# A change to a kernel

A Trainium2 kernel in raw Bass. Each change is traced through the code before it is run; then its result is given, and at the end why.

## The inputs

From the reference program:

~~~python
kernel_name = 'mk_flamingo_gated_d2_seqx_r8_573f72'
~~~

The reference program's inputs, by name, type and shape:

~~~text
x: float32 [8, 128, 512]
ctx_4096: float32 [8, 128, 512]
mask_BxSxS2_bk0: bool [8, 128, 128]
g_xattn: float32 [2]
g_ffn: float32 [2]
L0_xattn_position_bias: float32 [32, 128, 128]
L0_xattn_ln_weight: float32 [512]
L0_xattn_w_q: float32 [4096, 512]
L0_xattn_w_k: float32 [4096, 512]
L0_xattn_w_v: float32 [4096, 512]
L0_xattn_w_out: float32 [512, 4096]
L0_ffn_qweight: int32 [64, 512]
L0_ffn_qzeros: int32 [4, 64]
L0_ffn_scales: float32 [4, 512]
L0_ffn_bias: float32 [512]
L1_xattn_Wq_w: float32 [512, 512]
L1_xattn_Wq_b: float32 [512]
L1_xattn_Wk_w: float32 [512, 512]
L1_xattn_Wk_b: float32 [512]
L1_xattn_fn_w: float32 [512]
L1_xattn_qn_w: float32 [512]
L1_xattn_kn_w: float32 [512]
L1_ffn_base_W: float32 [512, 512]
L1_ffn_base_b: float32 [512]
L1_ffn_router_W: float32 [15, 512]
L1_ffn_router_b: float32 [15]
L1_ffn_A: float32 [8, 16, 512]
L1_ffn_B: float32 [8, 512, 16]
L1_ffn_expert_map: int32 [15]
~~~

## The kernel

This version passes the check below. Parts that the changes do not touch are left out, as marked.

~~~python
from contextlib import ExitStack
import concourse.bass as bass
from concourse import mybir
import numpy as np
P = 128
B = 8
D = 512
KC = D // P
TOK = B * P
HEADS = 32
GH = 4
GROUPS = HEADS // GH
NEXP = 8
RANK = 16
ER = NEXP * RANK
ROUT = 2 * NEXP - 1
RAW = 256
# ... lines 18 to 25 left out
UNITS = (["k0a", "k0b"] + [f"v{b}" for b in range(B)] + ["q0a", "q0b"]
# ... lines 27 to 31 left out
DVE_UNITS = [u for u in UNITS if u[0] in "op"]
PASSES = ((0, 0), (0, 1), (1, 0))
def build(nc, a, out):
# ... lines 35 to 37 left out
    def place(name, shape, dt):
        size = int(np.prod(shape[1:])) * (1 if dt == u8 else 4)
        t = nc.alloc_sbuf_tensor_at(name, shape, dt, offset=cursor[0])
        cursor[0] += -(-size // 64) * 64
        assert cursor[0] <= nc.sbuf_usable_end, (name, cursor[0])
        return t
# ... lines 44 to 47 left out
    tg = place("tg", [P, 4], fp32)
# ... lines 49 to 87 left out
    cs = place("cs", [P, B, D], fp32)
    wt_a = place("wt_a", [P, 2, KC, D], fp32r)
    wt_f = place("wt_f", [P, 2, KC, D], fp32r)
    kt1_at = cursor[0]
    kt1 = place("kt1", [P, B, KC, P], fp32)
# ... lines 93 to 101 left out
    bkr = place("bkr", [P, D], fp32)
# ... lines 103 to 105 left out
    consts = place("consts", [P, ROUT * ROUT + NEXP], fp32)
    assert cursor[0] <= after_qk
    cursor[0] = after_qk
    wt_q = place("wt_q", [P, 2, KC, D], fp32r)
    tmp = place("tmp", [P, B, D], fp32)
    HB = B // 2
    tt = place("tt", [P, HB, 2, KC, P], fp32r)
    qt1 = place("qt1", [P, B, KC, P], fp32)
    qf = qt1[:, :, :, :].rearrange("p u c t -> p u (c t)")
    wra = place("wra", [P, 2, KC, RAW], fp32r)
    rows = place("rows", [P, 3, D], fp32)
    R_FFN, R_BQ, R_BASE = range(3)
    emap = place("emap", [P, ROUT], fp32)
    onehot = place("onehot", [P, NEXP, ROUT], fp32)
    pr1 = place("pr1", [P, B, P], fp32)
    pt1 = place("pt1", [P, B, P], fp32)
    cmp = place("cmp", [P, 2, HB, ROUT, ROUT], fp32)
    wexp = place("wexp", [P, HB, NEXP, ROUT], fp32)
    wsum = place("wsum", [P, B, NEXP], fp32)
# ... lines 125 to 132 stand in the diff
        def sem(name):
            return ctx.enter_context(nc.semaphore(name))
        s_const = sem("const_in")
        s_cin = [sem(f"ctx_in{q}") for q in range(4)]
        s_xin = [sem(f"x_in{q}") for q in range(2)]
        s_min = sem("mask_in")
# ... lines 139 to 159 left out
        s_dev = sem("dve_emptied")
        s_s = sem("scores_done")
        s_sadd = sem("scores_read")
        s_smax = sem("scores_max")
        s_nmax = sem("negmax_done")
        s_exp = sem("exp_done")
# ... lines 166 to 172 left out
        s_out = sem("stored")
        ahead = SLOTS // 2
        npairs = GROUPS * NCH // 2
        ix = {c: i for i, c in enumerate(CHUNKS)}
        un = {u: i for i, u in enumerate(UNITS)}
        ax = {u: i for i, u in enumerate(ACT_UNITS)}
# ... lines 179 to 185 stand in the diff
        S = {n: sem(f"t_{n}") for n in names}
        s_cl = [sem(f"t_ctx_in{q}") for q in range(4)]
        s_xl = [sem(f"t_x_in{q}") for q in range(2)]
        s_rk, s_rf, s_rq, s_rbase, s_rra, s_rest = (sem(f"t_raw_{n}") for n in ("key", "ffn", "query", "base", "ra", "rest"))
        s_fnw = sem("t_fnw_in")
        s_early = sem("t_early_in")
        s_wh = sem("t_weights_hi")
        s_wl = sem("t_weights_lo")
        s_wf = sem("t_ffn_weights")
        W_KEY, W_FFN, W_QRY, W_BASE, W_RA = (KC * n for n in range(5))
        s_prep = sem("t_dve_prep")
        last_proj = GROUPS * NUNIT + un[f"q{GH - 1}b"] + 1
        last_unit = (GROUPS + 1) * NUNIT
        HALVES = [range(0, HB), range(HB, B)]
        part = lambda q: slice(q * HB, q * HB + HB)
        def wchunk(n, c):
            if n == W_RA:
                raw = stage[:, 0:2, :].rearrange("p a (b n) -> p (a b) n", b=2)[:, c, :]
                return raw, wra[:, 0, c, :], wra[:, 1, c, :]
# ... lines 205 to 207 left out
        with nc.Block() as block:
            @block.sync
            def _(sp):
# ... lines 211 to 227 left out
                for j in range(NCH // 2 - ahead):
                    sp.wait_ge(s_wlo, (GROUPS - 1) * NCH + 2 * j + 2)
                    load((GROUPS - 1) * (NCH // 2) + j + ahead, j % ahead)
                sp.wait_ge(s_unit, last_proj)
                for q in range(4):
                    sp.dma_start(cs[:, 2 * q:2 * q + 2, :], a["ctx"][:, 2 * q:2 * q + 2, :]).then_inc(s_cl[q], 16)
                    if q == 0:
                        sp.dma_start(fnw[:, :], a["fnw"].partition_broadcast(P)).then_inc(s_fnw, 16)
                    if q == 1:
                        sp.wait_ge(s_wlo, GROUPS * NCH)
# ... lines 238 to 241 left out
                sp.dma_start(bkr[:, :], a["bk"].partition_broadcast(P)).then_inc(s_early, 16)
                sp.dma_start(rb[:, :], a["rb"].partition_broadcast(P)).then_inc(s_early, 16)
                sp.dma_start(emap_i[:, :], a["emap"].partition_broadcast(P)).then_inc(s_early, 16)
                sp.dma_start(consts[:, :], a["consts"].partition_broadcast(P)).then_inc(s_early, 16)
                sp.dma_start(wbm[:, :], a["w_bm"]).then_inc(s_early, 16)
                sp.wait_ge(s_unit, last_unit)
                sp.dma_start(rows[:, :, :], a["rows"].partition_broadcast(P)).then_inc(s_rest, 16)
                for q in range(2):
                    sp.dma_start(tmp[:, part(q), :], a["x"][:, part(q), :]).then_inc(s_xl[q], 16)
                sp.wait_ge(s_wl, W_KEY + KC)
                sp.dma_start(stage[:, 0:KC, :], a["w_qry"]).then_inc(s_rq, 16)
                sp.wait_ge(s_wl, W_FFN + KC)
                sp.dma_start(stage[:, KC:2 * KC, :], a["w_base"]).then_inc(s_rbase, 16)
                sp.wait_ge(s_wl, W_QRY + KC)
# ... lines 256 to 261 left out
            def _(pool):
# ... lines 263 to 301 left out
                pool.tensor_scalar(kms[:, :], kss[:, :], 1.0 / D, EPS_RMS1, ALU.mult, ALU.add).then_inc(s_g, 1)
# ... lines 303 to 310 left out
                def w_split_lo(n):
                    for c in range(KC):
                        raw, hi, lo = wchunk(n, c)
                        pool.wait_ge(s_wh, n + c + 1)
                        pool.tensor_tensor(lo, raw, hi.bitcast(fp32), ALU.subtract).then_inc(s_wl, 1)
                def add_row(q, row, xn, done):
                    pool.wait_ge(S["rows"], 2)
                    for u in HALVES[q]:
                        pool.wait_ge(S[xn], u + 1)
                        pool.tensor_tensor(acc[:, u, :], acc[:, u, :], rows[:, row, :], ALU.add).then_inc(S[done], 1)
                def half_root(q, sig, dst, src, done):
                    pool.wait_ge(S[sig], q + 1)
                    pool.tensor_tensor(dst[:, part(q)], src[:, part(q)], mhalf[:, 0:HB], ALU.pow).then_inc(S[done], 1)
                pool.wait_ge(s_fnw, 16)
                w_split_lo(W_KEY)
# ... lines 326 to 345 stand in the diff
                for q in range(2):
                    add_row(q, R_BASE, "xn2", "rsb")
            @block.scalar
            def _(act):
                act.dma_start(ident[:, :], a["ident"]).then_inc(s_const, 16)
                act.dma_start(gates[:, :], a["gates"].partition_broadcast(P)).then_inc(s_const, 16)
                act.dma_start(cols[:, :, :], a["cols"]).then_inc(s_const, 16)
                act.wait_ge(s_const, 48)
                act.activation(tg[:, :], gates[:, :], ACT.Tanh).then_inc(s_a, 1)
                for b in range(B):
                    act.wait_ge(s_cT, b + 1)
                    act.activation(ct[:, 0, :, b * P:(b + 1) * P], bank[b][:, :].rearrange("p (c t) -> p c t", c=KC),
                                   ACT.Copy).then_inc(s_chi, 1)
                for b in range(B):
                    if b >= 2:
                        act.wait_ge(s_css, b - 1)
                    act.activation(kt[:, half(b % 2)], craw[:, b, :], ACT.Square,
                                   accum_out=kss[:, b:b + 1]).then_inc(s_css, 1)
                def w_hi(g, c):
# ... lines 365 to 374 left out
                    act.activation(hi, stage[:, i % SLOTS, :], ACT.Copy).then_inc(s_whi, 1)
                def empty(g, u):
# ... lines 377 to 382 left out
                    act.activation(dst, bank[i % RING][:, :], ACT.Copy).then_inc(s_aev, 1)
                def exps(g, h):
                    for s in range(2):
                        act.wait_ge(s_nmax, g * 2 * GH + 2 * h + s + 1)
                        for b in range(4 * s, 4 * s + 4):
                            act.activation(prob[:, b, :], prob[:, b, :], ACT.Exp, bias=nmax[:, b:b + 1],
                                           accum_out=esum[:, b:b + 1]).then_inc(s_exp, 1)
                def ao_hi(g, h):
                    for s in range(2):
                        act.wait_ge(s_pv, g * 2 * GH + 2 * h + s + 1)
                        act.activation(ao[:, h, 0, half(s)], bank[6 + s][:, :], ACT.Copy).then_inc(s_aohi, 1)
                def x_hi(b):
                    act.wait_ge(s_xT, b + 1)
                    for c in range(KC):
                        act.activation(xt[:, 0, c, b * P:(b + 1) * P], bank[4 + b % 4][:, c * P:(c + 1) * P],
                                       ACT.Copy, scale=cols[:, 0, c:c + 1]).then_inc(s_xhi, 1)
# ... lines 399 to 431 left out
                def w_split_hi(n, c, ready, count):
                    raw, hi, lo = wchunk(n, c)
                    act.wait_ge(ready, count)
                    act.activation(hi, raw, ACT.Copy).then_inc(s_wh, 1)
                def split_hi(u, t, used, done):
                    act.wait_ge(S[t], u + 1)
                    if used:
                        act.wait_ge(S[used], (u - HB if u >= HB else u + HB) + 1)
                    act.activation(tt[:, u % HB, 0, :, :], bank[u][:, :].rearrange("p (c t) -> p c t", c=KC),
                                   ACT.Copy).then_inc(S[done], 1)
                def squares(u, sig, src, junk, dst, done):
                    act.wait_ge(S[sig], u + 1)
                    act.activation(junk, src, ACT.Square, accum_out=dst[:, u:u + 1]).then_inc(S[done], 1)
                def normed(u, n):
                    act.wait_ge(S[f"nr{n}"], u + 1 if n == 2 else u // HB + 1)
                    dst, src = tmp[:, u, :], acc[:, u, :]
                    if n == 0:
                        dst, src = dst.rearrange("p (s r) -> p r s", s=8), src.rearrange("p (r s) -> p r s", s=8)
                    act.activation(dst, src, ACT.Identity, bias=nmr[:, u:u + 1],
                                   scale=rs1[:, u:u + 1]).then_inc(S[f"xn{n}"], 1)
                def weighted(u, t, dst, col, done):
                    act.wait_ge(S[t], u + 1)
                    for c in range(KC):
                        ins = act.activation(dst[:, u, c, :], bank[u][:, c * P:(c + 1) * P], ACT.Copy,
                                             scale=cols[:, col, c:c + 1])
                    ins.then_inc(S[done], 1)
                for c in range(KC):
                    if c == 0:
                        act.wait_ge(s_unit, last_proj)
                    w_split_hi(W_KEY, c, s_rk, 16)
                for u in range(B):
                    if u % 2 == 0:
                        act.wait_ge(s_cl[u // 2], 16)
                    act.activation(cs[:, u, :], cs[:, u, :], ACT.Copy, scale=krr[:, u:u + 1]).then_inc(S["k_sc"], 1)
                act.wait_ge(s_unit, last_unit)
                for u in HALVES[0]:
                    split_hi(u, "k_T", None, "k_hi")
                w_split_hi(W_FFN, 0, s_wf, 1)
# ... lines 470 to 524 stand in the diff
                        act.wait_ge(S["o_mm"], u - HB + 1)
                    else:
                        act.wait_ge(S["q_mm"], u + HB + 1)
                    act.activation(tt[:, u % HB, 0, :, :], bank[u][:, :].rearrange("p (c t) -> p c t", c=KC),
                                   ACT.Copy).then_inc(S["hi2"], 1)
                def router_exp(q):
                    act.wait_ge(S["router"], 10 * q + 3)
                    act.activation(rt[:, 1, part(q), :], rt[:, 0, part(q), :], ACT.Exp).then_inc(S["lg_exp"], 1)
                def hw_out(u):
                    act.wait_ge(S["hw_T"], u + 1)
                    act.activation(pt1[:, u, :], bank[(u + HB) % B][:, 0:P], ACT.Copy).then_inc(S["hw_out"], 1)
                for u in HALVES[0]:
                    normed(u, 2)
# ... lines 538 to 540 left out
                for u in HALVES[0]:
                    ra_out(u)
# ... lines 543 to 555 left out
            def _(dve):
                dve.sem_inc(s_dev, len(DVE_UNITS))
# ... lines 558 to 573 left out
                dve.tensor_tensor(msq[:, :], rstd[:, :], rstd[:, :], ALU.mult).then_inc(s_d, 1)
                dve.wait_ge(s_d, 2 * B + 2)
                dve.tensor_tensor(rscale[:, :], msq[:, :], mv[:, :, 1], ALU.mult).then_inc(s_mf, 1)
                dve.wait_ge(s_mf, 1)
                dve.tensor_scalar(msq[:, :], rscale[:, :], EPS_RMS0, None, ALU.add).then_inc(s_d, 1)
                for b in range(B):
                    dve.tensor_scalar(acc[:, b, :], xraw[:, b, :], mv[:, b, 0:1], rstd[:, b:b + 1],
                                      ALU.subtract, ALU.mult).then_inc(s_h, 1)
                dve.wait_ge(s_g, 3)
                for b in range(B):
                    dve.wait_ge(s_h, b + 1)
                    dve.tensor_scalar(xraw[:, b, :], acc[:, b, :], rrms[:, b:b + 1], None, ALU.mult).then_inc(s_xr, 1)
# ... lines 586 to 588 left out
                dve.tensor_scalar(maskneg[:, :, :], maskf[:, :, :], 1.0, -MASKED, ALU.subtract, ALU.mult).then_inc(s_mneg, 1)
                dve.tensor_reduce(anykey[:, :], maskf[:, :, :], AX, ALU.max).then_inc(s_mf, 1)
                for b in range(B):
                    dve.wait_ge(s_xhi, b * KC + KC)
                    for c in range(KC):
                        dve.scalar_tensor_tensor(out=xt[:, 1, c, b * P:(b + 1) * P], in0=bank[4 + b % 4][:, c * P:(c + 1) * P],
                                                 scalar=cols[:, 0, c:c + 1],
                                                 in1=xt[:, 0, c, b * P:(b + 1) * P].bitcast(fp32),
                                                 op0=ALU.mult, op1=ALU.subtract).then_inc(s_xlo, 1)
                dve.wait_ge(s_mf, 3)
                def softmax_in(g, h):
                    n = g * 2 * GH + 2 * h
                    dve.wait_ge(s_bm, g * GH + h + 1)
                    for s in range(2):
# ... lines 603 to 609 left out
                        dve.tensor_scalar(nmax[:, bs], rinv[:, bs], -1.0, None, ALU.mult).then_inc(s_nmax, 1)
                def softmax_out(g, h, s):
                    n = g * 2 * GH + 2 * h + s
                    bs = slice(4 * s, 4 * s + 4)
                    dve.wait_ge(s_exp, g * B * GH + h * B + 4 * s + 4)
                    dve.reciprocal(rinv[:, bs], esum[:, bs]).then_inc(s_rinv, 1)
                    dve.wait_ge(s_rinv, 2 * n + 1)
                    dve.tensor_tensor(rinv[:, bs], rinv[:, bs], anykey[:, bs], ALU.mult).then_inc(s_rinv, 1)
                    dve.wait_ge(s_rinv, 2 * n + 2)
                    dve.tensor_tensor(prob[:, bs, :], prob[:, bs, :],
                                      rinv[:, bs].unsqueeze(2).to_broadcast([P, 4, P]), ALU.mult).then_inc(s_p, 1)
                def pt_out(g, h):
                    for s in range(2):
                        dve.wait_ge(s_pt, g * 2 * GH + 2 * h + s + 1)
                        dve.tensor_copy(pt[:, 4 * s:4 * s + 4, :],
                                        bank[6 + s][:, :].rearrange("p (b k) -> p b k", b=4)).then_inc(s_pte, 1)
# ... lines 626 to 630 left out
                def add_out(g, u):
                    i, b = un[u], int(u[1])
                    dve.wait_ge(s_unit, g * NUNIT + NUNIT + i + 1)
                    dve.wait_ge(s_dev, g * len(DVE_UNITS) + len(DVE_UNITS) + dx[u] - 7)
                    dve.tensor_tensor(acc[:, b, :], acc[:, b, :], bank[i % RING][:, :], ALU.add).then_inc(s_dev, 1)
# ... lines 636 to 656 left out
                def mean_square(q, sig, src, dst, done):
                    dve.wait_ge(S[sig], (q + 1) * HB)
                    dve.tensor_scalar(dst[:, part(q)], src[:, part(q)], 1.0 / D, EPS_RMS1, ALU.mult, ALU.add).then_inc(S[done], 1)
                def x_stats(u, n, x):
                    dve.wait_ge(S[x], u + 1)
                    dve.bn_stats(st1[:, u, :], acc[:, u, :]).then_inc(S[f"bn{n}"], 1)
                    dve.wait_ge(S[f"bn{n}"], u + 1)
                    dve.bn_aggr(mv1[:, u, :], st1[:, u, :]).then_inc(S[f"ag{n}"], 1)
                def variances(q, n):
                    dve.wait_ge(S[f"ag{n}"], (q + 1) * HB)
                    dve.tensor_scalar(ve1[:, part(q)], mv1[:, part(q), 1], EPS_LN, None, ALU.add).then_inc(S[f"ve{n}"], 1)
                def offsets(q, n):
                    dve.wait_ge(S[f"rs{n}"], q + 1)
                    dve.scalar_tensor_tensor(out=nmr[:, part(q)], in0=mv1[:, part(q), 0], scalar=-1.0, in1=rs1[:, part(q)],
                                             op0=ALU.mult, op1=ALU.mult).then_inc(S[f"nr{n}"], 1)
                def offset(u):
                    dve.wait_ge(S["rs2"], u + 1)
                    dve.scalar_tensor_tensor(out=nmr[:, u:u + 1], in0=mv1[:, u, 0:1], scalar=-1.0, in1=rs1[:, u:u + 1],
                                             op0=ALU.mult, op1=ALU.mult).then_inc(S["nr2"], 1)
                def split_lo(u, hi, done):
                    dve.wait_ge(S[hi], u + 1)
                    dve.tensor_tensor(tt[:, u % HB, 1, :, :], bank[u][:, :].rearrange("p (c t) -> p c t", c=KC),
                                      tt[:, u % HB, 0, :, :].bitcast(fp32), ALU.subtract).then_inc(S[done], 1)
                def biased(u, sig, row, dst, done):
                    dve.wait_ge(S[sig], u + 1)
                    dve.tensor_tensor(dst, bank[u][:, :], row, ALU.add).then_inc(S[done], 1)
                def gated(u, sig, scalar, done):
                    dve.wait_ge(S[sig], u + 1)
                    dve.scalar_tensor_tensor(out=acc[:, u, :], in0=bank[u][:, :], scalar=scalar, in1=acc[:, u, :],
                                             op0=ALU.mult, op1=ALU.add).then_inc(S[done], 1)
                def x1(u):
                    dve.wait_ge(s_xl[u // HB], 16)
                    dve.scalar_tensor_tensor(out=acc[:, u, :], in0=acc[:, u, :], scalar=tg[:, 0:1], in1=tmp[:, u, :],
                                             op0=ALU.mult, op1=ALU.add).then_inc(S["x1"], 1)
                def dequant(c):
                    if c:
                        dve.wait_ge(s_wf, c)
                    for h in range(2):
                        ps = slice(h * 64, h * 64 + 64)
                        dve.tensor_scalar(wint[ps, :], qw[ps, :], 4 * (2 * c + h), 15,
                                          ALU.logical_shift_right, ALU.bitwise_and).then_inc(s_prep, 1)
                    dve.wait_ge(s_prep, 9 + 3 * c + 2)
                    dve.tensor_tensor(stage[:, KC + c, :], wint[:, :], zint[:, :], ALU.subtract).then_inc(s_prep, 1)
                    dve.wait_ge(s_prep, 9 + 3 * c + 3)
                    dve.tensor_tensor(stage[:, KC + c, :], stage[:, KC + c, :], scl[:, :], ALU.mult).then_inc(s_wf, 1)
                dve.wait_ge(s_rf, 48)
                for s in range(8):
                    dve.tensor_scalar(zint[:, :].rearrange("p (j s) -> p j s", s=8)[:, :, s], zq[:, :], 4 * s, 15,
                                      ALU.logical_shift_right, ALU.bitwise_and).then_inc(s_prep, 1)
# ... lines 706 to 788 stand in the diff
                    dve.tensor_scalar(ri1[:, part(q)], ri1[:, part(q)], tg[:, 1:2], None, ALU.mult).then_inc(S["s_rg"], 1)
                    dve.wait_ge(S["s_rg"], q + 1)
                    for u in HALVES[q]:
                        gated(u, "pv", ri1[:, u:u + 1], "x3")
# ... lines 793 to 800 stand in the diff
                dve.tensor_tensor(onehot[:, :, :], emap[:, :].unsqueeze(1).to_broadcast([P, NEXP, ROUT]),
                                  consts[:, ROUT * ROUT:].unsqueeze(2).to_broadcast([P, NEXP, ROUT]), ALU.is_equal).then_inc(s_prep, 1)
                dve.wait_ge(s_prep, 23)
                dve.tensor_scalar(onehot[:, :, :], onehot[:, :, :], LORA_SCALE, None, ALU.mult).then_inc(s_prep, 1)
                dve.wait_ge(s_prep, 24)
                tri = consts[:, 0:ROUT * ROUT].rearrange("p (n m) -> p n m", n=ROUT).unsqueeze(1).to_broadcast([P, HB, ROUT, ROUT])
                def router(q):
                    us = part(q)
                    lg, ex, pk, rank = (rt[:, i, us, :] for i in range(4))
                    bc = [P, HB, ROUT]
                    pm = ex.unsqueeze(2).to_broadcast([P, HB, ROUT, ROUT])
                    pn = ex.unsqueeze(3).to_broadcast([P, HB, ROUT, ROUT])
# ... lines 813 to 816 left out
                    dve.wait_ge(S["ra_out"], (q + 1) * HB)
                    then(1, dve.tensor_tensor(lg, qf[:, us, ER:ER + ROUT], rb[:, :].unsqueeze(1).to_broadcast(bc), ALU.add))
                    then(2, dve.tensor_reduce(nm1[:, us], lg, AX, ALU.max))
                    then(3, dve.tensor_tensor(lg, lg, nm1[:, us].unsqueeze(2).to_broadcast(bc), ALU.subtract))
                    dve.wait_ge(S["lg_exp"], q + 1)
                    then(4, dve.tensor_reduce(es1[:, us], ex, AX, ALU.add))
                    then(5, dve.reciprocal(ri1[:, us], es1[:, us]))
                    then(6, dve.tensor_tensor(ex, ex, ri1[:, us].unsqueeze(2).to_broadcast(bc), ALU.mult))
# ... lines 825 to 827 left out
                    dve.tensor_tensor(cmp[:, 1], cmp[:, 1], tri, ALU.mult).then_inc(S["gt"], 1)
# ... lines 829 to 831 left out
                    then(7, dve.tensor_reduce(rank, cmp[:, 0], AX, ALU.add))
                    then(8, dve.scalar_tensor_tensor(out=pk, in0=rank, scalar=float(NEXP), in1=ex, op0=ALU.is_lt, op1=ALU.mult))
                    then(9, dve.tensor_tensor(wexp[:, :], onehot[:, :, :].unsqueeze(1).to_broadcast([P, HB, NEXP, ROUT]),
                                              pk.unsqueeze(2).to_broadcast([P, HB, NEXP, ROUT]), ALU.mult))
                    then(10, dve.tensor_reduce(wsum[:, us, :], wexp[:, :], AX, ALU.add))
                    for u in HALVES[q]:
# ... lines 838 to 845 stand in the diff
                router(1)
                for u in range(B):
                    dve.wait_ge(S["rsb"], u + 1)
                    gated(u, "o_mm2", tg[:, 3:4], "x4")
            @block.tensor
            def _(pe):
                pe.sem_inc(s_unit, NUNIT)
                pe.wait_ge(s_const, 48)
                for b in range(B):
                    if b % 2 == 0:
                        pe.wait_ge(s_cin[b // 2], 16)
                    for c in range(KC):
                        mm = pe.transpose(bank[b][:, c * P:(c + 1) * P], craw[:, b, c * P:(c + 1) * P], ident[:, :])
# ... lines 859 to 867 left out
                def bank_free(g, u):
                    i = un[u]
                    before = UNITS[i - RING]
                    if before in dx:
                        n = dx[before] + 1 + (len(DVE_UNITS) if i >= RING else 0)
                        pe.wait_ge(s_dev, g * len(DVE_UNITS) + n)
# ... lines 874 to 898 left out
                def scores(g, h):
                    pe.wait_ge(s_aev, g * len(ACT_UNITS) + ax[f"q{h}b"] + 1)
                    for s in range(2):
                        pe.wait_ge(s_sadd, g * 2 * GH + 2 * h + s + 1)
                        for b in range(4 * s, 4 * s + 4):
                            mm = pe.matmul(bank[4 + s][:, (b - 4 * s) * P:(b - 4 * s + 1) * P],
                                           qt[:, b * P:(b + 1) * P], kt[:, b * P:(b + 1) * P], start=True, stop=True)
                        mm.then_inc(s_s, 1)
# ... lines 907 to 966 left out
                with pe.Fori(1, GROUPS) as g:
                    group(g, False)
                def transpose(us, waits, src, done, n=KC, to=lambda u: u):
                    for u in us:
                        for w in waits:
                            pe.wait_ge(S[w], u + 1)
                        for c in range(n):
                            mm = pe.transpose(bank[to(u)][:, c * P:(c + 1) * P], src[:, u, c * P:(c + 1) * P], ident[:, :])
                        mm.then_inc(S[done], 1)
                def product(u, lo, w, n, done, to, last=True):
                    pe.wait_ge(S[lo], u + 1)
                    for c in range(KC):
                        for i, j in PASSES:
                            mm = pe.matmul(bank[to][:, 0:n], tt[:, u % HB, i, c, :], w[:, j, c, :],
# ... lines 981 to 1029 stand in the diff
                pe.wait_ge(S["ra_out"], B)
                def experts(u):
                    pe.wait_ge(S["hw_out"], u + 1)
                    pe.matmul(bank[u][:, :], pt1[:, u, :], wbm[:, :], start=False, stop=True).then_inc(S["o_mm2"], 1)
                transpose(HALVES[0], ["hw"], tmp, "hw_T", n=1, to=lambda u: HB + u)
                for u in HALVES[0]:
                    experts(u)
                for u in HALVES[1]:
                    pe.wait_ge(S["hw_out"], u - HB + 1)
                    product(u, "lo2", wt_a, D, "o_mm", u, last=False)
                pe.wait_ge(S["x4"], HB)
                transpose(HALVES[1], ["hw"], tmp, "hw_T", n=1, to=lambda u: u - HB)
# ... lines 1042 to 1093 left out
~~~

## The check

Each version is built for the chip and then run in the instruction-level simulator with its race detector on. The run must end, and the outputs must be finite and agree with the reference within bounds. A version can fail by a data race, a semaphore race, a deadlock, NaN or inf, wrong values, a read of memory that it has not written, or a refusal by the build. The simulator fills memory that was never written with NaN and refuses most reads of bytes that still belong to an earlier tile. The race detector takes semaphore waits and drains, with what follows from them, as order. Queue order serves between TensorE's matmuls and transposes, except in the row-tile case below; on another engine it does not order a compute instruction's write after an earlier compute instruction's read, whatever the distance. It also counts as data races, when nothing orders them, two engines on one PSUM bank and 32-partition quadrant, reads included; two matmuls from different row tiles of one tiling mode into one bank and quadrant; and two Pool instructions in which different Q7 cores both read or both write the same 16 partitions, the cores being counted from each operand's start partition. A wait on an engine's compute instruction covers its earlier compute instructions. Most reads of SBUF or PSUM bytes last written under another tensor's name are refused, padding included.

## Change 1, to the kernel above

~~~diff
--- before.py
+++ after.py
@@ -125,8 +125,8 @@
     rt = place("rt", [P, 4, B, ROUT], fp32)
     st1 = place("st1", [P, B, 6], fp32)
     mv1 = place("mv1", [P, B, 2], fp32)
-    k2ss, k2ms, k2rr, ve1, rs1, nmr, qss, qms, qrr, nm1, es1, ri1 = (
-        place(n, [P, B], fp32) for n in ("k2ss", "k2ms", "k2rr", "ve1", "rs1", "nmr", "qss", "qms", "qrr", "nm1", "es1", "ri1"))
+    k2ss, k2ms, k2rr, ve1, rs1, nmr, qss, qms, qrr, qsc, nm1, es1, ri1 = (
+        place(n, [P, B], fp32) for n in ("k2ss", "k2ms", "k2rr", "ve1", "rs1", "nmr", "qss", "qms", "qrr", "qsc", "nm1", "es1", "ri1"))
     ctx = ExitStack()
     with ctx:
         bank = [ctx.enter_context(nc.psum_tensor(f"bank{i}", [P, D], fp32)) for i in range(8)]
@@ -179,7 +179,7 @@
         dx = {u: i for i, u in enumerate(DVE_UNITS)}
         half = lambda s: slice(s * 512, s * 512 + 512)
         names = ["k_sc", "k_fn", "k_T", "k_hi", "k_lo", "k_mm", "k_b", "k2_ss", "k2_ms", "k2_rr",
-                 "k_n", "k_T2", "k_out", "x1", "y0", "x2", "q_mm", "q_b", "q_ss", "q_ms", "q_rr", "q_n", "q_T",
+                 "k_n", "k_T2", "k_out", "x1", "y0", "x2", "q_mm", "q_b", "q_ss", "q_ms", "q_rr", "s_scale", "q_T",
                  "q_outa", "q_outd", "s_mm", "s_max", "s_neg", "s_exp", "s_ri", "s_rg", "p_T", "p_out", "pv", "x3",
                  "ra", "ra_out", "lg_exp", "router", "hw", "hw_T", "hw_out", "o_mm", "x4", "rows", "rsf", "rsb", "gt", "o_mm2"]
         names += [f"{n}{i}" for i in range(3) for n in ("bn", "ag", "ve", "rs", "nr", "xn", "T", "hi", "lo")]
@@ -326,20 +326,20 @@
                 for u in range(B):
                     pool.wait_ge(S["k_sc"], u + 1)
                     pool.tensor_tensor(cs[:, u, :], cs[:, u, :], fnw[:, :], ALU.mult).then_inc(S["k_fn"], 1)
+                half_root(0, "ve0", rs1, ve1, "rs0")
                 w_split_lo(W_FFN)
-                for q in range(2):
-                    half_root(q, "ve0", rs1, ve1, "rs0")
+                half_root(1, "ve0", rs1, ve1, "rs0")
+                half_root(0, "k2_ms", k2rr, k2ms, "k2_rr")
+                add_row(0, R_FFN, "xn0", "rsf")
+                half_root(1, "k2_ms", k2rr, k2ms, "k2_rr")
+                half_root(0, "ve1", rs1, ve1, "rs1")
+                add_row(1, R_FFN, "xn0", "rsf")
                 w_split_lo(W_QRY)
-                for q in range(2):
-                    add_row(q, R_FFN, "xn0", "rsf")
-                for q in range(2):
-                    half_root(q, "k2_ms", k2rr, k2ms, "k2_rr")
-                half_root(0, "ve1", rs1, ve1, "rs1")
                 half_root(1, "ve1", rs1, ve1, "rs1")
                 w_split_lo(W_BASE)
+                half_root(0, "q_ms", qrr, qms, "q_rr")
                 w_split_lo(W_RA)
-                for q in range(2):
-                    half_root(q, "q_ms", qrr, qms, "q_rr")
+                half_root(1, "q_ms", qrr, qms, "q_rr")
                 for u in range(B):
                     pool.wait_ge(S["ve2"], u + 1)
                     pool.tensor_tensor(rs1[:, u:u + 1], ve1[:, u:u + 1], mhalf[:, 0:1], ALU.pow).then_inc(S["rs2"], 1)
@@ -470,55 +470,70 @@
                 w_split_hi(W_FFN, 1, s_wf, 2)
                 split_hi(4, "k_T", "k_mm", "k_hi")
                 split_hi(5, "k_T", "k_mm", "k_hi")
-                w_split_hi(W_FFN, 2, s_wf, 3)
                 split_hi(6, "k_T", "k_mm", "k_hi")
                 split_hi(7, "k_T", "k_mm", "k_hi")
+                for u in HALVES[0]:
+                    normed(u, 0)
+                w_split_hi(W_FFN, 2, s_wf, 3)
                 w_split_hi(W_FFN, 3, s_wf, 4)
-                for q in range(2):
-                    for u in HALVES[q]:
-                        normed(u, 0)
-                    if q == 0:
-                        for u in HALVES[0]:
-                            split_hi(u, "T0", "k_mm", "hi0")
-                    for u in HALVES[q]:
-                        squares(u, "k_b", qf[:, u, :], kt1[:, u, :, :].rearrange("p c t -> p (c t)"), k2ss, "k2_ss")
+                for u in HALVES[0]:
+                    split_hi(u, "T0", "k_mm", "hi0")
+                for u in HALVES[1]:
+                    normed(u, 0)
+                for u in range(B):
+                    squares(u, "k_b", qf[:, u, :], kt1[:, u, :, :].rearrange("p c t -> p (c t)"), k2ss, "k2_ss")
+                for u in HALVES[1]:
+                    split_hi(u, "T0", "y0", "hi0")
                 for c in range(KC):
                     w_split_hi(W_QRY, c, s_rq, 16)
-                for u in HALVES[1]:
-                    split_hi(u, "T0", "y0", "hi0")
+                for u in HALVES[0]:
+                    normed(u, 1)
+                for u in HALVES[0]:
+                    weighted(u, "k_T2", kt1, 2, "k_out")
                 for c in range(KC):
                     if c == 0:
                         act.wait_ge(S["k_mm"], B)
                     w_split_hi(W_BASE, c, s_rbase, 16)
                 for u in HALVES[0]:
+                    split_hi(u, "T1", "y0", "hi1")
+                for u in HALVES[1]:
+                    weighted(u, "k_T2", kt1, 2, "k_out")
+                for u in HALVES[1]:
                     normed(u, 1)
-                for u in range(B):
-                    weighted(u, "k_T2", kt1, 2, "k_out")
-                for u in HALVES[0]:
-                    split_hi(u, "T1", "y0", "hi1")
-                for u in HALVES[1]:
-                    normed(u, 1)
-                for u in HALVES[0]:
-                    squares(u, "q_b", tmp[:, u, :], qf[:, u, :], qss, "q_ss")
-                for u in HALVES[1]:
-                    split_hi(u, "T1", "q_mm", "hi1")
+                def queries_squares(u):
+                    if u:
+                        act.wait_ge(S["q_ss"], u)
+                    squares(u, "q_b", tmp[:, u, :], pt1[:, HB:B, :].rearrange("p u t -> p (u t)"), qss, "q_ss")
+                for u in HALVES[0]:
+                    queries_squares(u)
+                split_hi(4, "T1", "q_mm", "hi1")
+                split_hi(5, "T1", "q_mm", "hi1")
+                weighted(0, "q_T", qt1, 1, "q_outa")
+                weighted(2, "q_T", qt1, 1, "q_outa")
+                split_hi(6, "T1", "q_mm", "hi1")
+                split_hi(7, "T1", "q_mm", "hi1")
                 for c in range(KC):
                     w_split_hi(W_RA, c, s_rra, 16)
-                for u in HALVES[1]:
-                    squares(u, "q_b", tmp[:, u, :], qf[:, u, :], qss, "q_ss")
-                for u in range(0, B, 2):
-                    weighted(u, "q_T", qt1, 1, "q_outa")
-                for q in range(2):
+                def scores_exp(q):
                     for u in HALVES[q]:
                         act.wait_ge(S["s_neg"], q + 1)
                         act.activation(pr1[:, u, :], bank[u][:, 0:P], ACT.Exp, bias=nm1[:, u:u + 1],
-                                       scale=float(D) ** -0.5, accum_out=es1[:, u:u + 1]).then_inc(S["s_exp"], 1)
-                for u in range(B):
-                    act.wait_ge(S["p_T"], u + 1)
-                    act.activation(pt1[:, u, :], bank[u][:, 0:P], ACT.Copy).then_inc(S["p_out"], 1)
+                                       scale=qsc[:, u:u + 1], accum_out=es1[:, u:u + 1]).then_inc(S["s_exp"], 1)
+                def probs_out(q):
+                    for u in HALVES[q]:
+                        act.wait_ge(S["p_T"], u + 1)
+                        act.activation(pt1[:, u, :], bank[u][:, 0:P], ACT.Copy).then_inc(S["p_out"], 1)
+                scores_exp(0)
+                for u in HALVES[1]:
+                    queries_squares(u)
+                probs_out(0)
+                weighted(4, "q_T", qt1, 1, "q_outa")
+                weighted(6, "q_T", qt1, 1, "q_outa")
+                scores_exp(1)
+                probs_out(1)
                 def ra_out(u):
                     act.wait_ge(S["ra"], u + 1)
-                    act.activation(qf[:, u, 0:ER + ROUT], bank[HB + u % HB][:, 0:ER + ROUT], ACT.Copy).then_inc(S["ra_out"], 1)
+                    act.activation(qf[:, u, 0:ER + ROUT], bank[u][:, 0:ER + ROUT], ACT.Copy).then_inc(S["ra_out"], 1)
                 def split_hi2(u):
                     act.wait_ge(S["T2"], u + 1)
                     if u >= HB:
@@ -706,83 +721,89 @@
                 dve.wait_ge(s_prep, 8)
                 dve.tensor_scalar(zint[:, :], zint[:, :], 1, None, ALU.add).then_inc(s_prep, 1)
                 dve.wait_ge(s_prep, 9)
-                for u in HALVES[0]:
-                    split_lo(u, "k_hi", "k_lo")
-                dequant(0)
-                dequant(1)
-                split_lo(4, "k_hi", "k_lo")
-                split_lo(5, "k_hi", "k_lo")
-                dequant(2)
-                split_lo(6, "k_hi", "k_lo")
-                split_lo(7, "k_hi", "k_lo")
-                dequant(3)
-                dve.wait_ge(s_rest, 16)
-                for row, g in ((R_FFN, 2), (R_BASE, 3)):
-                    dve.tensor_scalar(rows[:, row, :], rows[:, row, :], tg[:, g:g + 1], None, ALU.mult).then_inc(S["rows"], 1)
-                dve.wait_ge(s_early, 80)
-                for q in range(2):
+                def x1_half(q):
                     for u in HALVES[q]:
-                        if u == 0:
-                            dve.wait_ge(s_dev, (GROUPS + 1) * len(DVE_UNITS))
                         x1(u)
                     for u in HALVES[q]:
                         x_stats(u, 0, "x1")
                     variances(q, 0)
+                def x2(u):
+                    dve.wait_ge(S["rsf"], u + 1)
+                    gated(u, "y0", tg[:, 2:3], "x2")
+                    x_stats(u, 1, "x2")
+                def keys_normed(q):
+                    mean_square(q, "k2_ss", k2ss, k2ms, "k2_ms")
+                    dve.wait_ge(S["k2_rr"], q + 1)
                     for u in HALVES[q]:
-                        biased(u, "k_mm", bkr[:, :], qf[:, u, :], "k_b")
-                    offsets(q, 0)
-                    if q == 0:
-                        for u in HALVES[0]:
-                            split_lo(u, "hi0", "lo0")
-                for q in range(2):
-                    mean_square(q, "k2_ss", k2ss, k2ms, "k2_ms")
-                for q in range(2):
-                    for u in HALVES[q]:
-                        dve.wait_ge(S["k2_rr"], q + 1)
                         dve.tensor_scalar(qf[:, u, :], qf[:, u, :], k2rr[:, u:u + 1], None, ALU.mult).then_inc(S["k_n"], 1)
-                for u in HALVES[1]:
-                    split_lo(u, "hi0", "lo0")
-                for q in range(2):
-                    for u in HALVES[q]:
-                        dve.wait_ge(S["rsf"], u + 1)
-                        gated(u, "y0", tg[:, 2:3], "x2")
-                        x_stats(u, 1, "x2")
-                    variances(q, 1)
-                    offsets(q, 1)
-                for u in HALVES[0]:
-                    split_lo(u, "hi1", "lo1")
+                for u in HALVES[0]:
+                    split_lo(u, "k_hi", "k_lo")
+                dequant(0)
+                dequant(1)
+                dve.wait_ge(s_rest, 16)
+                for row, g in ((R_FFN, 2), (R_BASE, 3)):
+                    dve.tensor_scalar(rows[:, row, :], rows[:, row, :], tg[:, g:g + 1], None, ALU.mult).then_inc(S["rows"], 1)
+                dve.wait_ge(s_dev, (GROUPS + 1) * len(DVE_UNITS))
+                x1_half(0)
+                split_lo(4, "k_hi", "k_lo")
+                split_lo(5, "k_hi", "k_lo")
+                offsets(0, 0)
+                dve.wait_ge(s_early, 80)
+                for u in HALVES[0]:
+                    biased(u, "k_mm", bkr[:, :], qf[:, u, :], "k_b")
+                split_lo(6, "k_hi", "k_lo")
+                split_lo(7, "k_hi", "k_lo")
+                dequant(2)
+                dequant(3)
+                split_lo(0, "hi0", "lo0")
+                split_lo(1, "hi0", "lo0")
+                x1_half(1)
+                split_lo(2, "hi0", "lo0")
+                split_lo(3, "hi0", "lo0")
+                offsets(1, 0)
+                for u in HALVES[1]:
+                    biased(u, "k_mm", bkr[:, :], qf[:, u, :], "k_b")
+                keys_normed(0)
+                split_lo(4, "hi0", "lo0")
+                split_lo(5, "hi0", "lo0")
+                x2(0)
+                x2(1)
+                split_lo(6, "hi0", "lo0")
+                x2(2)
+                split_lo(7, "hi0", "lo0")
+                x2(3)
+                variances(0, 1)
+                keys_normed(1)
+                offsets(0, 1)
+                x2(4)
+                x2(5)
+                x2(6)
+                split_lo(0, "hi1", "lo1")
+                split_lo(1, "hi1", "lo1")
+                x2(7)
+                variances(1, 1)
+                split_lo(2, "hi1", "lo1")
+                split_lo(3, "hi1", "lo1")
+                offsets(1, 1)
                 for u in HALVES[0]:
                     biased(u, "q_mm", rows[:, R_BQ, :], tmp[:, u, :], "q_b")
-                for u in HALVES[1]:
-                    split_lo(u, "hi1", "lo1")
-                mean_square(0, "q_ss", qss, qms, "q_ms")
-                def q_n(u):
-                    dve.wait_ge(S["q_rr"], u // HB + 1)
-                    dve.tensor_scalar(tmp[:, u, :], tmp[:, u, :], qrr[:, u:u + 1], None, ALU.mult).then_inc(S["q_n"], 1)
                 def q_outd(u):
                     dve.wait_ge(S["q_T"], u + 1)
                     for c in range(KC):
                         ins = dve.tensor_scalar(qt1[:, u, c, :], bank[u][:, c * P:(c + 1) * P], cols[:, 1, c:c + 1],
                                                 None, ALU.mult)
                     ins.then_inc(S["q_outd"], 1)
-                for u in HALVES[0]:
-                    q_n(u)
-                for u in HALVES[1]:
-                    biased(u, "q_mm", rows[:, R_BQ, :], tmp[:, u, :], "q_b")
-                mean_square(1, "q_ss", qss, qms, "q_ms")
-                q_outd(1)
-                q_outd(3)
-                for u in HALVES[1]:
-                    q_n(u)
-                q_outd(5)
-                q_outd(7)
-                for q in range(2):
+                def scores_max(q):
                     for u in HALVES[q]:
                         dve.wait_ge(S["s_mm"], u + 1)
                         dve.tensor_reduce(nm1[:, u:u + 1], bank[u][:, 0:P], AX, ALU.max).then_inc(S["s_max"], 1)
+                    dve.wait_ge(S["q_rr"], q + 1)
+                    dve.tensor_scalar(qsc[:, part(q)], qrr[:, part(q)], float(D) ** -0.5, None, ALU.mult).then_inc(S["s_scale"], 1)
                     dve.wait_ge(S["s_max"], (q + 1) * HB)
-                    dve.tensor_scalar(nm1[:, part(q)], nm1[:, part(q)], -float(D) ** -0.5, None, ALU.mult).then_inc(S["s_neg"], 1)
-                for q in range(2):
+                    dve.wait_ge(S["s_scale"], q + 1)
+                    dve.scalar_tensor_tensor(out=nm1[:, part(q)], in0=nm1[:, part(q)], scalar=-1.0, in1=qsc[:, part(q)],
+                                             op0=ALU.mult, op1=ALU.mult).then_inc(S["s_neg"], 1)
+                def x3_half(q):
                     dve.wait_ge(S["s_exp"], (q + 1) * HB)
                     dve.reciprocal(ri1[:, part(q)], es1[:, part(q)]).then_inc(S["s_ri"], 1)
                     dve.wait_ge(S["s_ri"], q + 1)
@@ -793,8 +814,28 @@
                         x_stats(u, 2, "x3")
                         dve.wait_ge(S["ag2"], u + 1)
                         dve.tensor_scalar(ve1[:, u:u + 1], mv1[:, u, 1:2], EPS_LN, None, ALU.add).then_inc(S["ve2"], 1)
-                        if u:
+                        if u % HB:
                             offset(u - 1)
+                split_lo(4, "hi1", "lo1")
+                split_lo(5, "hi1", "lo1")
+                mean_square(0, "q_ss", qss, qms, "q_ms")
+                q_outd(1)
+                q_outd(3)
+                split_lo(6, "hi1", "lo1")
+                split_lo(7, "hi1", "lo1")
+                scores_max(0)
+                for u in HALVES[1]:
+                    biased(u, "q_mm", rows[:, R_BQ, :], tmp[:, u, :], "q_b")
+                mean_square(1, "q_ss", qss, qms, "q_ms")
+                q_outd(5)
+                q_outd(7)
+                scores_max(1)
+                x3_half(0)
+                for u in HALVES[0]:
+                    if u == HB - 1:
+                        offset(u)
+                    split_lo(u, "hi2", "lo2")
+                x3_half(1)
                 offset(B - 1)
                 dve.tensor_copy(emap[:, :], emap_i[:, :]).then_inc(s_prep, 1)
                 dve.wait_ge(s_prep, 22)
@@ -838,8 +879,6 @@
                         dve.tensor_tensor(tmp[:, u, 0:ER].rearrange("p (e r) -> p e r", e=NEXP),
                                           qf[:, u, 0:ER].rearrange("p (e r) -> p e r", e=NEXP),
                                           wsum[:, u, :].unsqueeze(2).to_broadcast([P, NEXP, RANK]), ALU.mult).then_inc(S["hw"], 1)
-                for u in HALVES[0]:
-                    split_lo(u, "hi2", "lo2")
                 router(0)
                 for u in HALVES[1]:
                     split_lo(u, "hi2", "lo2")
@@ -981,49 +1020,66 @@
                                            start=(c == 0 and i + j == 0), stop=(c == KC - 1 and i == 1 and last))
                     mm.then_inc(S[done], 1)
                 pe.wait_ge(s_dev, (GROUPS + 1) * len(DVE_UNITS))
-                for q in range(2):
-                    transpose(HALVES[q], ["k_fn"], cs, "k_T")
-                    if q == 0:
-                        pe.wait_ge(s_wl, W_KEY + KC)
-                    for u in HALVES[q]:
-                        product(u, "k_lo", wt_a, D, "k_mm", u)
-                for q in range(2):
-                    transpose(HALVES[q], ["xn0", "k_b"], tmp, "T0")
-                    if q == 0:
-                        pe.wait_ge(s_wl, W_FFN + KC)
-                    for u in HALVES[q]:
-                        product(u, "lo0", wt_f, D, "y0", u)
-                transpose(range(B), ["k_n", "x2"], qf, "k_T2")
-                for q in range(2):
-                    transpose(HALVES[q], ["xn1", "k_out"], tmp, "T1")
-                    if q == 0:
-                        pe.wait_ge(s_wl, W_QRY + KC)
-                    for u in HALVES[q]:
-                        product(u, "lo1", wt_q, D, "q_mm", u)
-                for q in range(2):
-                    transpose(HALVES[q], ["q_n"], tmp, "q_T")
+                transpose(HALVES[0], ["k_fn"], cs, "k_T")
+                pe.wait_ge(s_wl, W_KEY + KC)
+                for u in HALVES[0]:
+                    product(u, "k_lo", wt_a, D, "k_mm", u)
+                transpose(HALVES[1], ["k_fn"], cs, "k_T")
+                for u in (4, 5):
+                    product(u, "k_lo", wt_a, D, "k_mm", u)
+                transpose(HALVES[0], ["xn0", "k_b"], tmp, "T0")
+                for u in (6, 7):
+                    product(u, "k_lo", wt_a, D, "k_mm", u)
+                pe.wait_ge(s_wl, W_FFN + KC)
+                for u in (0, 1):
+                    product(u, "lo0", wt_f, D, "y0", u)
+                transpose(HALVES[1], ["xn0", "k_b"], tmp, "T0")
+                for u in (2, 3, 4, 5):
+                    product(u, "lo0", wt_f, D, "y0", u)
+                transpose(HALVES[0], ["k_n", "x2"], qf, "k_T2")
+                for u in (6, 7):
+                    product(u, "lo0", wt_f, D, "y0", u)
+                transpose(HALVES[0], ["xn1", "k_out"], tmp, "T1")
+                pe.wait_ge(s_wl, W_QRY + KC)
+                for u in (0, 1):
+                    product(u, "lo1", wt_q, D, "q_mm", u)
+                transpose(HALVES[1], ["k_n", "x2"], qf, "k_T2")
+                for u in (2, 3):
+                    product(u, "lo1", wt_q, D, "q_mm", u)
+                transpose(HALVES[1], ["xn1", "k_out"], tmp, "T1")
+                transpose(HALVES[0], ["q_b"], tmp, "q_T")
+                def scores(q):
                     for u in HALVES[q]:
                         pe.wait_ge(S["q_outd" if u % 2 else "q_outa"], u // 2 + 1)
                         for c in range(KC):
                             mm = pe.matmul(bank[u][:, 0:P], qt1[:, u, c, :], kt1[:, u, c, :], start=(c == 0), stop=(c == KC - 1))
                         mm.then_inc(S["s_mm"], 1)
-                for q in range(2):
-                    transpose(HALVES[q], ["s_exp"], pr1, "p_T", n=1)
+                def attention(q):
                     for u in HALVES[q]:
                         pe.wait_ge(S["p_out"], u + 1)
                         pe.matmul(bank[u][:, :], pt1[:, u, :], cs[:, u, :], start=True, stop=True).then_inc(S["pv"], 1)
+                for u in (4, 5):
+                    product(u, "lo1", wt_q, D, "q_mm", u)
+                scores(0)
+                for u in (6, 7):
+                    product(u, "lo1", wt_q, D, "q_mm", u)
+                transpose(HALVES[0], ["s_exp"], pr1, "p_T", n=1)
+                transpose(HALVES[1], ["q_b"], tmp, "q_T")
+                attention(0)
+                scores(1)
+                transpose(HALVES[1], ["s_exp"], pr1, "p_T", n=1)
+                attention(1)
                 pe.wait_ge(s_wl, W_RA + KC)
                 for u in HALVES[0]:
                     transpose([u], ["xn2"], tmp, "T2")
                     if u:
-                        pe.wait_ge(S["x3"], HB + u)
-                        product(u - 1, "lo2", wra, RAW, "ra", HB + u - 1)
-                pe.wait_ge(S["x3"], B)
-                product(HB - 1, "lo2", wra, RAW, "ra", B - 1)
-                for u in HALVES[0]:
+                        product(u - 1, "lo2", wra, RAW, "ra", u - 1)
+                product(HB - 1, "lo2", wra, RAW, "ra", HB - 1)
+                pe.wait_ge(s_wl, W_BASE + KC)
+                for u in HALVES[0]:
+                    pe.wait_ge(S["ra_out"], u + 1)
                     product(u, "lo2", wt_a, D, "o_mm", u, last=False)
                 for u in HALVES[1]:
-                    pe.wait_ge(S["ra_out"], u - HB + 1)
                     transpose([u], ["xn2"], tmp, "T2")
                 for u in HALVES[1]:
                     product(u, "lo2", wra, RAW, "ra", u)
~~~

### Trace

1. Hunks in order.
- Placement: adds `qsc` [P,B], 32 bytes padded to 64.
- Names: `q_n` becomes `s_scale`.
- Pool: half roots, `add_row` and the low splits of weights are interleaved anew.
- ACT: `normed`, `split_hi`, `squares`, `weighted` and exps are reordered. The junk of the query squares moves from `qf` to `pt1[:, 4:8]`, exp's scale becomes `qsc`, and `ra_out` reads `bank[u]`.
- DVE: the prologue is split by halves, `q_n` is gone, `scores_max` and `x3_half` are new, `offset` uses `u % HB`, and `split_lo(u,"hi2","lo2")` for 0..3 moves ahead of `x3_half(1)`.
- DVE tail: the old hi2 loop is removed.
- PE: the order is interleaved. `q_T` waits on `q_b`, and `ra` goes to banks 0..3.

2. Is the algebra kept? Scores now use q+bias without its row factor. `qsc = qrr * D^-0.5` is positive, `nm1 = max * -1 * qsc`, and exp uses `scale=qsc, bias=nm1`. A per-row factor commutes with the transpose, the column weight and the product. `scale=qsc[:, u:u+1]` is a per-partition pointer, which the Trainium skill's ScalarE page allows. The writer of `qsc` counts on `s_scale`, DVE waits for it, and `s_neg` carries it to ACT. Values hold.

3. Weight chunks. ACT's high order is KEY, FFN, QRY, BASE, RA, and Pool's low order is the same, so the counts 4, 8, 12, 16, 20 keep their meaning. `dequant(c)` waits for `s_prep` 9+3c+2 and +3. The four calls end at 21 and the `emap` copy makes 22, so the moved calls keep every count.

4. First stretch. DVE runs k_lo 0..3, dequant 0 and 1, x1 of half 0, then k_lo 4 and 5. ACT needs `s_wf` 2 before `split_hi(4)`, and that is met. `normed(0..3,0)` needs `nr0`=1, from `offsets(0,0)` after k_lo 5. That needs `rs0`=1, which Pool gives right after k_fn. `w_split_hi(W_FFN,2)` then finds `s_wf` 3 after k_lo 7, and k_lo 7 needs only `split_hi(7)`, which ACT issued before `normed`. No circle here.

5. tt slots. `split_hi(0,"T0","k_mm")` waits for k_mm 5, the last user of slot 0. `split_hi(4,"T0","y0")` waits for y0 1, and `split_hi(0,"T1","y0")` for y0 5. `split_hi(7,"T1","q_mm")` waits for q_mm 4. Each low write waits for its high, and each product waits for its low, so slots are reused only after their matmuls.

6. Middle stretch. DVE `x2(0)` needs rsf 1. Pool reaches `add_row(0)` after `half_root(0,k2_ms)`, which `keys_normed(0)` has fed. `keys_normed(1)` needs k2_rr 2, and Pool gives it before `ve1`. `offsets(0,1)` needs rs1 1, which is next on Pool. PE's `k_T2` of 4..7 needs x2 8. DVE reaches it after lo1 of 0 and 1, which ACT feeds before `weighted(4..7)`. This advances too. Does `mv1` get overwritten under `offsets(0,0)`? `x2(u)` waits rsf, which follows xn0, which follows nr0: ordered.

7. Query part. The `pt1[:, 4:8]` junk is written eight times. `act.wait_ge(S["q_ss"], u)` orders the writes, and `probs_out(1)` comes behind p_T 5, s_exp 5, s_neg 2, q_rr 2 and q_ss 8. `qt1` aliases `qf`, but `q_T` comes after all of `k_T2` on PE. `q_outa` counts 0,2,4,6 and `q_outd` counts 1,3,5,7, matching `u // 2 + 1`. `scores(0)` needs q_outd 2, which DVE gives before it waits for hi1 7. `tmp[:, 4..7]` is squared after `scores_exp(0)`, and PE has issued q_mm 6 and 7 by then. `attention(0)` precedes `scores(1)`, and `scores_max(1)` precedes `x3_half(0)`, with no cycle among these.

8. `x3_half(0)`: u=0 has no offset, u=1 gives `offset(0)`, u=2 `offset(1)`, u=3 `offset(2)`. So nr2 stands at 3 on leaving. Then comes

`if u == HB - 1: offset(u)` / `split_lo(u, "hi2", "lo2")`.

By hand, DVE waits for hi2 1, then hi2 2, then hi2 3. Only at u=3 does it issue `offset(3)`, which makes nr2 4. DVE starts its queue in order, so three low splits stand before the fourth `nr2`. Can ACT produce hi2 3 with nr2 at 3?

9. ACT side: `for u in HALVES[0]: normed(u, 2)`, where `normed` for n=2 waits `S["nr2"] >= u+1`. `normed(3,2)` therefore needs nr2 4. The three lines after it, where `split_hi2` of the first half must stand, are left out. Cases: if the high splits follow the whole loop, DVE stalls at hi2 1 while ACT stalls in `normed(3,2)`. If they trail by one, as PE does with `transpose([u])` and `product(u - 1)`, then hi2 1 follows `normed(1)` and hi2 2 follows `normed(2)`. But hi2 3 follows `normed(3)`, and DVE is held at u=2. Both circles are closed: DVE waits for hi2, ACT for nr2 4, and nr2 4 stands behind DVE's wait. A form that issues `split_hi2(u)` straight after `normed(u)` would escape. Three lines fit the trailing form well, but they are unseen.

10. Does another instruction raise nr2 meanwhile? `offset` is its only printed source, and `x3_half(1)` is later on DVE. In the old code all eight offsets came before any hi2 wait, so either ACT form was free then. The removed order carried exactly this protection.

11. PE around it: T2(0), T2(1), ra(0) on lo2 1, T2(2), ra(1), T2(3) on xn2 4. PE adds no freedom, since T2(3) also needs `normed(3)`. Banks: `ra` writes `bank[u]` after lo2 has read T2, and `o_mm` waits for `ra_out`. T2(4..7) go to banks 4..7 after xn2. These are ordered.

12. Weighing: the earlier parts hold in order, values and slots. The one place that does not close is `offset(3)` behind `split_lo(0..2,"hi2")`. With ACT batching or trailing its splits it stops on every schedule, before the outputs are finished. The remaining doubt lies in the three unseen ACT lines. The forecast is a deadlock between DVE and ACT.

Verdict before the run: it deadlocks (chance of passing: 17 in 100).

### Result

The version deadlocked.

~~~text
DeadlockException: Deadlock detected!
simulate(): machine quiescent with 50 timeline(s) still parked — deadlock:
  core 0 I-1344: parked on SemWait { wait: SyncWait { sync_type: semaphore, id: 217, ant_name: Some("t_nr2"), wait_mode: sem_ge_imm, wait_value: Some(4), wait_reg: None }, receive_overhead_ns: 8 }
  core 0 I-2246: parked on SemWait { wait: SyncWait { sync_type: semaphore, id: 220, ant_name: Some("t_hi2"), wait_mode: sem_ge_imm, wait_value: Some(3), wait_reg: None }, receive_overhead_ns: 7 }
  core 0 I-284: parked on SemWait { wait: SyncWait { sync_type: semaphore, id: 189, ant_name: Some("t_x4"), wait_mode: sem_ge_imm, wait_value: Some(1), wait_reg: None }, receive_overhead_ns: 0 }
  core 0 I-4435: parked on SemWait { wait: SyncWait { sync_type: semaphore, id: 218, ant_name: Some("t_xn2"), wait_mode: sem_ge_imm, wait_value: Some(4), wait_reg: None }, receive_overhead_ns: 29 }
[cut]
~~~

## Trying a fix

Steps 8 to 10 found this fault. I-1344, waiting for `t_nr2` 4, is ACT's `normed(3, 2)`; I-2246, waiting for `t_hi2` 3, is DVE's `split_lo(2, "hi2", "lo2")`, ahead of `offset(3)`. PE's I-4435 waits for `t_xn2` 4. The message is cut.

~~~diff
--- before.py
+++ after.py
@@ -833,6 +833,6 @@
                 x3_half(0)
                 for u in HALVES[0]:
-                    if u == HB - 1:
-                        offset(u)
+                    if u == 0:
+                        offset(HB - 1)
                     split_lo(u, "hi2", "lo2")
                 x3_half(1)
~~~

`offset(3)` now comes before every wait for hi2. It needs only rs2 4, which Pool gives from ve2 4, already issued in `x3_half(0)`, so `normed(3, 2)` and the high splits can follow. The counts of `nr2` stay in order: 4 here, then 5 to 8. No space or semaphore is added. The remaining risk is a later race or cycle that the deadlock hid, likely in the unseen ACT tail; the printed bank and slot waits there hold. Chance of passing: 85 in 100.

The patched version passed the check.

The run confirms that the order of `offset(3)` against the hi2 splits was the fault, and no second one shows; it was not run on a chip. The patch cures it. It gives up having the low splits of 0..2 ahead of `offset(3)`. A place just before `split_lo(2, "hi2", "lo2")` would likely do as well, since DVE had already passed its waits for hi2 1 and 2, but it leans on left-out ACT lines.

## Why change 1 failed

The rule comes from the code's own waits: an increment must not stand behind a wait that can be met only after it. Before the change all eight offsets stood before the first hi2 wait, so this order held whatever form ACT's splits took. The Trainium skill's page on hangs lists an unsatisfiable set of semaphore waits as a cause, so a chip would hang too.

The trace in hindsight. The forecast was right. Steps 8 and 9 decided it. Step 7 is false at "PE has issued q_mm 6 and 7 by then". PE issues those products after `scores(0)`, and `scores_exp(0)` needs only s_neg 1. The first square after it, u = 4, waits for q_b 5, hence q_mm 5. Step 9 rested on left-out ACT lines and offered three forms. That DVE stopped at hi2 3 points to the trailing form: batched splits would have parked it at 1, and splits straight after `normed` would not have closed this cycle. The recounts of s_prep (21, then 22) and of the tt slots hold, and the patched version passed without touching them.

To carry over. When a consumer's waits are moved between a per-unit producer's increments on one engine, check that each increment comes before any wait that the other engine can meet only after taking it; a producer that trails by one, like `offset(u - 1)`, leaves its last unit behind.
